# Weight-preparation stage: the down projection goes through the same two-level mix as gate and up, the first mix is redistributed between engines, the outer passes start earlier, and the FFN input split is done per token tile

A Trainium2 kernel in raw Bass, reviewed for correctness before it was run.

## The reference

~~~python
import numpy as np
import jax
import jax.numpy as jnp
def _softmax(x, axis=-1):
    return jax.nn.softmax(x, axis=axis)
def _gelu(x):
    return jax.nn.gelu(x, approximate=True)
def _silu(x):
    return jax.nn.silu(x)
def _sigmoid(x):
    return jax.nn.sigmoid(x)
def _layernorm(x, axis=-1, eps=1e-05):
    m = jnp.mean(x, axis=axis, keepdims=True)
    v = jnp.var(x, axis=axis, keepdims=True)
    return (x - m) / jnp.sqrt(v + eps)
def _scatter_add(tgt, idx, src, axis=0):
    return tgt.at[idx].add(src)
def _segment_sum(src, seg, n):
    return jax.ops.segment_sum(src, seg, n)
kernel_name = 'mk_seq_postln_d1_jaxref_r4_9e5422'
def setup_inputs(seed: int=0):
    np.random.seed(seed)
    _w = jnp.asarray
    def _L0_attn_setup():
        import jax, jax.numpy as jnp
        import numpy as np
        D_MODEL = 512
        H = 16
        HKV = 4
        DS = 32
        DG = 32
        DV = 64
        B, T = (2, 1024)
        MB = 64
        LW = 256
        ROPE_BASE = 10000.0
        NEG_INF = -1000000000.0
        def _rope(x, pos, base):
            d = x.shape[-1]
            inv_freq = 1.0 / base ** (jnp.arange(0, d, 2, dtype=jnp.float32) / d)
            ang = pos.astype(jnp.float32)[:, None] * inv_freq
            cos, sin = (jnp.cos(ang), jnp.sin(ang))
            x1, x2 = jnp.split(x, 2, axis=-1)
            return jnp.concatenate([x1 * cos - x2 * sin, x2 * cos + x1 * sin], axis=-1)
        key = jax.random.key(seed)
        ks = jax.random.split(key, 8)
        w = lambda k, sh: jax.random.normal(k, sh, jnp.float32) * 0.02
        return {'x': jax.random.normal(ks[0], (B, T, D_MODEL), jnp.float32), 'Wq_sem': w(ks[1], (D_MODEL, H * DS)), 'Wk_sem': w(ks[2], (D_MODEL, HKV * DS)), 'Wq_geo': w(ks[3], (D_MODEL, H * DG)), 'Wk_geo': w(ks[4], (D_MODEL, HKV * DG)), 'Wv': w(ks[5], (D_MODEL, HKV * DV)), 'Wo': w(ks[6], (H * DV, D_MODEL)), 'logit_scale': jnp.zeros((H,), jnp.float32)}
    _L0_attn_in = _L0_attn_setup()
    def _L0_ffn_setup():
        import jax, jax.numpy as jnp
        import numpy as np
        HIDDEN = 512
        INTER = 2048
        SCALE = 64.0
        def fwht(x):
            orig_shape = x.shape
            n = orig_shape[-1]
            x = x.reshape(-1, n)
            h = 1
            while h < n:
                x = x.reshape(-1, n // (2 * h), 2, h)
                a, b = (x[:, :, 0, :], x[:, :, 1, :])
                x = jnp.stack([a + b, a - b], axis=2).reshape(-1, n)
                h *= 2
            return (x / jnp.sqrt(jnp.asarray(n, x.dtype))).reshape(orig_shape)
        key = jax.random.key(seed)
        ks = jax.random.split(key, 8)
        inp = jax.random.normal(ks[0], (4, 512, HIDDEN), dtype=jnp.float32)
        SU_ug = jnp.where(jax.random.bernoulli(ks[1], 0.5, (HIDDEN,)), 1.0, -1.0).astype(jnp.float32)
        SU_dp = jnp.where(jax.random.bernoulli(ks[2], 0.5, (INTER,)), 1.0, -1.0).astype(jnp.float32)
        Wscale_ug = jax.random.uniform(ks[3], (2 * INTER,), jnp.float32, 0.5, 1.5)
        Wscale_dp = jax.random.uniform(ks[4], (HIDDEN,), jnp.float32, 0.5, 1.5)
        W_up = jax.random.normal(ks[5], (INTER, HIDDEN), dtype=jnp.float32) * 0.02
        W_gate = jax.random.normal(ks[6], (INTER, HIDDEN), dtype=jnp.float32) * 0.02
        W_down = jax.random.normal(ks[7], (HIDDEN, INTER), dtype=jnp.float32) * 0.02
        return {'input': inp, 'SU_ug': SU_ug, 'SU_dp': SU_dp, 'Wscale_ug': Wscale_ug, 'Wscale_dp': Wscale_dp, 'W_up': W_up, 'W_gate': W_gate, 'W_down': W_down}
    _L0_ffn_in = _L0_ffn_setup()
    _d = {'L0_attn_x': _L0_attn_in['x'], 'L0_attn_Wq_sem': _L0_attn_in['Wq_sem'], 'L0_attn_Wk_sem': _L0_attn_in['Wk_sem'], 'L0_attn_Wq_geo': _L0_attn_in['Wq_geo'], 'L0_attn_Wk_geo': _L0_attn_in['Wk_geo'], 'L0_attn_Wv': _L0_attn_in['Wv'], 'L0_attn_Wo': _L0_attn_in['Wo'], 'L0_attn_logit_scale': _L0_attn_in['logit_scale'], 'L0_ffn_SU_ug': _L0_ffn_in['SU_ug'], 'L0_ffn_SU_dp': _L0_ffn_in['SU_dp'], 'L0_ffn_Wscale_ug': _L0_ffn_in['Wscale_ug'], 'L0_ffn_Wscale_dp': _L0_ffn_in['Wscale_dp'], 'L0_ffn_W_up': _L0_ffn_in['W_up'], 'L0_ffn_W_gate': _L0_ffn_in['W_gate'], 'L0_ffn_W_down': _L0_ffn_in['W_down']}
    _x0 = _d['L0_attn_x']
    _d['L0_attn_x'] = jax.random.normal(jax.random.fold_in(jax.random.key(seed), 1), (4, 1024, 512), dtype=_x0.dtype)
    del _x0
    return _d
def reference(L0_attn_x, L0_attn_Wq_sem, L0_attn_Wk_sem, L0_attn_Wq_geo, L0_attn_Wk_geo, L0_attn_Wv, L0_attn_Wo, L0_attn_logit_scale, L0_ffn_SU_ug, L0_ffn_SU_dp, L0_ffn_Wscale_ug, L0_ffn_Wscale_dp, L0_ffn_W_up, L0_ffn_W_gate, L0_ffn_W_down):
    def _L0_attn_ref(x, Wq_sem, Wk_sem, Wq_geo, Wk_geo, Wv, Wo, logit_scale):
        import jax, jax.numpy as jnp
        import numpy as np
        D_MODEL = 512
        H = 16
        HKV = 4
        DS = 32
        DG = 32
        DV = 64
        B, T = (2, 1024)
        MB = 64
        LW = 256
        ROPE_BASE = 10000.0
        NEG_INF = -1000000000.0
        def _rope(x, pos, base):
            d = x.shape[-1]
            inv_freq = 1.0 / base ** (jnp.arange(0, d, 2, dtype=jnp.float32) / d)
            ang = pos.astype(jnp.float32)[:, None] * inv_freq
            cos, sin = (jnp.cos(ang), jnp.sin(ang))
            x1, x2 = jnp.split(x, 2, axis=-1)
            return jnp.concatenate([x1 * cos - x2 * sin, x2 * cos + x1 * sin], axis=-1)
        Bq, Tq = (x.shape[0], x.shape[1])
        split = lambda y, h, d: y.reshape(Bq, Tq, h, d).transpose(0, 2, 1, 3)
        q_sem = split(x @ Wq_sem, H, DS)
        k_sem = split(x @ Wk_sem, HKV, DS)
        q_geo = split(x @ Wq_geo, H, DG)
        k_geo = split(x @ Wk_geo, HKV, DG)
        v = split(x @ Wv, HKV, DV)
        pos = jnp.arange(Tq)
        q_geo = _rope(q_geo, pos, ROPE_BASE)
        k_geo = _rope(k_geo, pos, ROPE_BASE)
        remote = Tq - LW
        nblk = remote // MB
        pool = lambda a: jnp.concatenate([a[:, :, :remote].reshape(Bq, HKV, nblk, MB, a.shape[-1]).mean(axis=3), a[:, :, remote:]], axis=2)
        k_sem2, k_geo2, v2 = (pool(k_sem), pool(k_geo), pool(v))
        k_pos = jnp.concatenate([jnp.arange(nblk) * MB + (MB - 1), jnp.arange(remote, Tq)])
        rep = lambda a: jnp.repeat(a, H // HKV, axis=1)
        k_sem2, k_geo2, v2 = (rep(k_sem2), rep(k_geo2), rep(v2))
        scores = jnp.einsum('bhqd,bhkd->bhqk', q_sem, k_sem2) * (1.0 / jnp.sqrt(float(DS))) + jnp.einsum('bhqd,bhkd->bhqk', q_geo, k_geo2) * (1.0 / jnp.sqrt(float(DG)))
        scores = scores * jnp.exp(logit_scale)[None, :, None, None]
        mask = k_pos[None, :] <= pos[:, None]
        scores = jnp.where(mask[None, None], scores, NEG_INF)
        probs = jax.nn.softmax(scores, axis=-1)
        out = jnp.einsum('bhqk,bhkd->bhqd', probs, v2)
        out = out.transpose(0, 2, 1, 3).reshape(Bq, Tq, H * DV)
        return out @ Wo
    def _L0_ffn_ref(input, SU_ug, SU_dp, Wscale_ug, Wscale_dp, W_up, W_gate, W_down):
        import jax, jax.numpy as jnp
        import numpy as np
        HIDDEN = 512
        INTER = 2048
        SCALE = 64.0
        def fwht(x):
            orig_shape = x.shape
            n = orig_shape[-1]
            x = x.reshape(-1, n)
            h = 1
            while h < n:
                x = x.reshape(-1, n // (2 * h), 2, h)
                a, b = (x[:, :, 0, :], x[:, :, 1, :])
                x = jnp.stack([a + b, a - b], axis=2).reshape(-1, n)
                h *= 2
            return (x / jnp.sqrt(jnp.asarray(n, x.dtype))).reshape(orig_shape)
        n = SU_ug.shape[0]
        x = input.reshape(-1, n)
        x = fwht(x * SU_ug) / SCALE
        x_up = x @ W_up.T * (Wscale_ug[:INTER] * SCALE)
        x_gate = x @ W_gate.T * (Wscale_ug[INTER:] * SCALE)
        x = jax.nn.silu(x_gate) * x_up
        x = fwht(x * SU_dp) / SCALE
        x = x @ W_down.T * (Wscale_dp * SCALE)
        return x.reshape(input.shape)
    x = L0_attn_x
    x = _layernorm(x + _L0_attn_ref(x, L0_attn_Wq_sem, L0_attn_Wk_sem, L0_attn_Wq_geo, L0_attn_Wk_geo, L0_attn_Wv, L0_attn_Wo, L0_attn_logit_scale), axis=-1)
    x = _layernorm(x + _L0_ffn_ref(x, L0_ffn_SU_ug, L0_ffn_SU_dp, L0_ffn_Wscale_ug, L0_ffn_Wscale_dp, L0_ffn_W_up, L0_ffn_W_gate, L0_ffn_W_down), axis=-1)
    return x
_drawn_inputs = setup_inputs
def setup_inputs(seed=0):
    import zlib
    import numpy as np
    out = dict(_drawn_inputs(seed))
    spreads = {'L0_attn_logit_scale': (0.0, 2.0)}
    factors = {'L0_attn_Wq_sem': 8.0, 'L0_attn_Wk_sem': 8.0, 'L0_attn_Wq_geo': 8.0, 'L0_attn_Wk_geo': 8.0}
    for name, (base, spread) in spreads.items():
        noise = np.random.default_rng([zlib.crc32(name.encode()), seed]).standard_normal(out[name].shape)
        drawn = base * np.exp(spread * noise) if base else spread * noise
        out[name] = jnp.asarray(drawn.astype(out[name].dtype))
    for name, factor in factors.items():
        out[name] = (out[name] * factor).astype(out[name].dtype)
    return out
~~~

## The kernel before

This version passed the check below.

Parts that the change does not touch are left out, as marked.

~~~python
from contextlib import ExitStack
import concourse.bass as bass
from concourse import mybir
F32 = mybir.dt.float32
F32R = mybir.dt.float32r
ACT = mybir.ActivationFunctionType
ALU = mybir.AluOpType
AX = mybir.AxisListType
P = 128
B, T, D = 4, 1024, 512
H, HKV, DS, DG, DV = 16, 4, 32, 32, 64
REP = H // HKV
MB, LW = 64, 256
REMOTE = T - LW
NB = REMOTE // MB
NK = NB + 1
HALF = DG // 2
INTER = 2048
DC = D // P
IC = INTER // P
RT = REMOTE // P
LT = LW // P
TILES = RT + LT
QB = 256
RB = REMOTE // QB
NEG = -1.0e9
EPS = 1e-5
KEYS = NB + LW
HK = H // 2 * NK
HB = H // 2 * NB
FB = 512
FBLK = B * T // FB
FT = FB // P
class Signal:
    def __init__(self, ctx, nc, name, per):
        self.sem, self.per = ctx.enter_context(nc.semaphore(name)), per
# ... lines 37 to 40 left out
def tools(nc, ctx, sems, tag):
    def sb(name, shape, dt=F32):
        return ctx.enter_context(nc.sbuf_tensor(f"{tag}_{name}", shape, dt))
    def ps(name, shape):
        return ctx.enter_context(nc.psum_tensor(f"{tag}_{name}", shape, F32))
    def signal(name, per):
        return Signal(sems, nc, f"{tag}_{name}", per)
    def sem(name):
        return sems.enter_context(nc.semaphore(f"{tag}_{name}"))
# ... lines 50 to 59 left out
def attention_block(nc, sems, io, x1_dram, x1t_dram):
    ctx = ExitStack()
    with ctx:
# ... lines 63 to 110 left out
        VB = 2 * 4 * QB
# ... lines 112 to 169 left out
        NPT = [HKV * (tt + 1) for tt in range(LT)]
# ... lines 171 to 219 left out
        def _(pool):
# ... lines 221 to 230 left out
            def inverse_deviation(b, t):
                pool.wait_ge(*bn_s.now(b, 2 * t + 2))
                pool.wait_ge(*(normed.now(b, t - 1) if t >= 2 else normed.last(b, TILES - 1 + t)))
                r, m = rstd[:, t % 2, 0:1], rstd[:, t % 2, 1:2]
                pool.tensor_tensor(r, mv[:, t % 2, 1:2], power[:, 1:2], ALU.add).then_inc(var_s.sem, 1)
                pool.wait_ge(*var_s.now(b, t + 1))
                pool.tensor_tensor(r, r, power[:, 0:1], ALU.pow).then_inc(pow_s.sem, 1)
# ... lines 238 to 241 left out
            def split_x(b, n):
                pool.wait_ge(*xs_hi_s.now(b, n + 1))
                pool.tensor_tensor(xs_lo[:, n % 2, :, :], xt[:, :, n * QB:(n + 1) * QB],
                                   xs_hi[:, n % 2, :, :].bitcast(F32), ALU.subtract).then_inc(xs_lo_s.sem, 1)
            def normalise(b, tt, p):
                keys = NB + P * (tt + 1)
# ... lines 248 to 264 left out
        def _(act):
            prime(act, xs_hi_s, krot_sem, v_hi_s, kp_s, kt_hi_s, vb_hi_s, m_s, vwo_hi_s, exp_s, pt_hi_s, x1t_s,
                  qsem_s, qt_hi_s, lexp, tp_hi_s, o_hi_s, normed)
            for c in range(DC):
                act.dma_start(wq_raw[c], io["wq"][:, c, :]).then_inc(wq_in[c], 16)
            act.wait_ge(ls_in, 16)
            act.activation(scales[:, :], scales[:, :], ACT.Exp).then_inc(scale_exp, 1)
            def round_wo(c):
                act.wait_ge(wo_in[c], 16)
                act.activation(wo_hi[:, c, :], wo_raw[c], ACT.Copy).then_inc(wo_hi_s, 1)
            for c in range(DC):
                round_wo(c)
                act.wait_ge(wq_scaled, 3 * c + 3)
                act.activation(wq_hi[:, c, :], wq_raw[c], ACT.Copy).then_inc(wq_hi_s, 1)
            for c in range(DC, 8):
                round_wo(c)
            def split_x(b, n):
# ... lines 282 to 284 left out
                else:
                    act.wait_ge(*qg_ps.now(b, n - 1))
                act.activation(xs_hi[:, n % 2, :, :], xt[:, :, n * QB:(n + 1) * QB], ACT.Copy).then_inc(xs_hi_s.sem, 1)
            def pooled_hi(b, t):
                act.wait_ge(*pt_ps.now(b, t + 1))
                act.wait_ge(*(out_ps.now(b, t) if t else out_ps.last(b, TILES)))
                act.activation(pt_hi[:, :, :], mid[0:HK, 1, 0:2 * P].rearrange("p (a q) -> p a q", a=2), ACT.Copy).then_inc(pt_hi_s.sem, 1)
            def scale_x1(b, t):
                act.wait_ge(*rstd_s.now(b, 2 * t + 2))
                act.activation(x1[:, t % 2, :], x1[:, t % 2, :], ACT.Identity, bias=rstd[:, t % 2, 1:2],
                               scale=rstd[:, t % 2, 0:1]).then_inc(normed.sem, 1)
            def x1t_copy(b, t):
                act.wait_ge(*x1t_ps.now(b, t + 1))
                act.wait_ge(*(x1t_out[t % 2].now(b, 16 * (t // 2)) if t >= 2 else x1t_out[t % 2].last(b, 16 * (TILES // 2))))
                act.activation(x1t[:, t % 2, :], (tr if t < RT else acc)[:, :], ACT.Copy).then_inc(x1t_s.sem, 1)
            def plain_queries(b, tt):
                act.wait_ge(*qp_ps.now(b, 2 * tt + 1))
# ... lines 302 to 306 left out
            def transposed_queries(b, tt):
                act.wait_ge(*qt_ps.now(b, tt + 1))
                act.wait_ge(*out_ps.last(b, TILES))
                act.activation(q_hi[tt], flat(big[:, 0:2, :]).rearrange("p (c q) -> p c q", q=P), ACT.Copy).then_inc(qt_hi_s.sem, 1)
            with act.Fori(0, B) as b:
                split_x(b, 0)
# ... lines 313 to 316 left out
                act.wait_ge(wo_lo_s, 8)
                act.activation(krot[:, :, :, 0:DS], big[:, 2:4, 128:256].rearrange("p t (g e) -> p t g e", g=HKV), ACT.Copy).then_inc(krot_sem.sem, 1)
                act.activation(v_hi[:, :, :], big[:, 2:4, 256:512], ACT.Copy).then_inc(v_hi_s.sem, 1)
                act.wait_ge(*kp_ps.now(b, 1))
                act.wait_ge(*ktr_ps.last(b, 1))
                act.activation(kp[:, 128:512], acc[0:NK, 128:512], ACT.Copy).then_inc(kp_s.sem, 1)
                act.activation(kp[0:NB, 0:128], acc[0:NB, 0:128], ACT.Copy).then_inc(kp_s.sem, 1)
                act.wait_ge(*klt_ps.now(b, 1))
                act.wait_ge(*ls_ps.last(b, 8 * LT))
# ... lines 326 to 335 left out
                act.wait_ge(*vbd_s.now(b, 2))
                act.activation(vb_hi, vbd, ACT.Copy).then_inc(vb_hi_s.sem, 1)
                act.wait_ge(*m_ps.now(b, 1))
                act.activation(m_sb[:, :, :].rearrange("p (u v) n -> p u (v n)", u=2), mid[:, :, 0:2 * H * NB], ACT.Copy).then_inc(m_s.sem, 1)
                for a in range(2):
                    act.wait_ge(*vwo_ps.now(b, a + 1))
                    act.activation(vwo_hi[:, a, :], (acc, tr)[a][0:HK, :], ACT.Copy).then_inc(vwo_hi_s.sem, 1)
                split_x(b, 3)
                for t in range(RT + 3):
# ... lines 345 to 358 left out
                for tt in range(LT):
                    t = RT + tt
                    keys = NB + P * (tt + 1)
                    for g in range(HKV + 2):
                        if g >= 2:
                            for k in range(tt + 1):
                                n = (g - 2) * (tt + 1) + k
                                act.wait_ge(*tp_ps.now(b, n0 + n + 1))
                                act.wait_ge(*(pv_ps.now(b, n0 + n - 1) if tt or n >= 2 else vwo_ps.now(b, 2)))
                                act.activation(tp_hi[:, n % 2, :], mid[:, n % 2, :], ACT.Copy).then_inc(tp_hi_s.sem, 1)
                        if g < HKV:
                            for p in (2 * g, 2 * g + 1):
# ... lines 371 to 375 left out
                        if g >= 2:
# ... lines 377 to 379 left out
                            r, c = slice(64 * (g % 2), 64 * (g % 2) + 64), 4 * ((g - 2) // 2)
                            act.activation(qo_hi[r, c:c + 4, :].rearrange("p j q -> p (j q)"), tr[r, :], ACT.Copy).then_inc(o_hi_s.sem, 1)
                        if tt == 1 and g == 3:
                            scale_x1(b, t - 1)
# ... lines 384 to 390 left out
        def _(dve):
# ... lines 392 to 402 left out
            def lower_wq(c):
                dve.wait_ge(wq_hi_s, c + 1)
                dve.tensor_tensor(wq_lo[:, c, :], wq_raw[c], wq_hi[:, c, :].bitcast(F32), ALU.subtract).then_inc(wq_lo_s, 1)
            for c in range(DC):
                dve.wait_ge(wq_in[c], 16)
# ... lines 408 to 418 left out
            def pooled_lo(b, t):
                dve.wait_ge(*pt_hi_s.now(b, t + 1))
                dve.tensor_tensor(pt_lo[:, :, :], mid[0:HK, 1, 0:2 * P].rearrange("p (a q) -> p a q", a=2),
                                  pt_hi[:, :, :].bitcast(F32), ALU.subtract).then_inc(pt_lo_s.sem, 1)
            def rotate(b, sig, k, in1, in2, cos, sin, out1, out2, u, v):
                dve.tensor_tensor(u, in1, cos, ALU.mult).then_inc(sig.sem, 1)
                dve.tensor_tensor(v, in2, sin, ALU.mult).then_inc(sig.sem, 1)
                dve.wait_ge(*sig.now(b, k + 2))
                dve.tensor_tensor(out1, u, v, ALU.subtract).then_inc(sig.sem, 1)
                dve.wait_ge(*sig.now(b, k + 3))
                dve.tensor_tensor(u, in2, cos, ALU.mult).then_inc(sig.sem, 1)
                dve.tensor_tensor(v, in1, sin, ALU.mult).then_inc(sig.sem, 1)
                dve.wait_ge(*sig.now(b, k + 5))
                dve.tensor_tensor(out2, u, v, ALU.add).then_inc(sig.sem, 1)
            def residual(b, t):
                dve.wait_ge(*out_ps.now(b, t + 1))
                dve.wait_ge(*xn_in[t % 2].now(b, 16 * (t // 2 + 1)))
                dve.wait_ge(*(x1_out[t % 2].now(b, 16 * (t // 2)) if t >= 2 else x1_out[t % 2].last(b, 16 * (TILES // 2))))
                dve.wait_ge(*(x1t_ps.now(b, t - 1) if t >= 2 else x1t_ps.last(b, TILES - 1 + t)))
                dve.tensor_tensor(x1[:, t % 2, :], acc[:, :], xn[:, t % 2, :], ALU.add).then_inc(added.sem, 1)
                dve.wait_ge(*added.now(b, t + 1))
                dve.bn_stats(bn[:, t % 2, :], x1[:, t % 2, :]).then_inc(bn_s.sem, 1)
# ... lines 441 to 443 left out
            with dve.Fori(0, B) as b:
                dve.wait_ge(*xt_in.now(b, 16))
                dve.wait_ge(*kp_ps.last(b, 1))
                for c, (c0, c1, n) in enumerate(((0, REMOTE, NB), (REMOTE, T, 1))):
                    dve.tensor_reduce(xpool[:, :, NB * c:NB * c + n], xt[:, :, c0:c1].rearrange("p c (n m) -> p c n m", n=n),
                                      AX.X, ALU.add).then_inc(xsum.sem, 1)
                dve.wait_ge(*xsum.now(b, 2))
                dve.tensor_scalar(xpool[:, :, 0:NB], xpool[:, :, 0:NB], 1.0 / MB, None, ALU.mult).then_inc(xpool_s.sem, 1)
# ... lines 452 to 461 left out
                rotate(b, krope, 6, r2(0), r2(64), bc(rope[:, RT:TILES, 0, :], 2, HKV), bc(rope[:, RT:TILES, 1, :], 2, HKV),
                       krot[:, :, :, DS:DS + HALF], krot[:, :, :, DS + HALF:DS + DG], u2(kt1), u2(kt2))
                dve.tensor_tensor(v_lo[:, :, :], big[:, 2:4, 256:512], v_hi[:, :, :].bitcast(F32), ALU.subtract).then_inc(v_lo_s.sem, 1)
                dve.wait_ge(wo_lo_s, 8)
                dve.wait_ge(*kp_s.now(b, 2))
# ... lines 467 to 508 left out
                dve.wait_ge(*vb_hi_s.now(b, 1))
                dve.tensor_tensor(vb_lo, vbd, vb_hi.bitcast(F32), ALU.subtract).then_inc(vb_lo_s.sem, 1)
                rotate_queries(1)
                for a in range(2):
                    dve.wait_ge(*vwo_hi_s.now(b, a + 1))
                    dve.tensor_tensor(vwo_lo[:, a, :], (acc, tr)[a][0:HK, :], vwo_hi[:, a, :].bitcast(F32), ALU.subtract).then_inc(vwo_lo_s.sem, 1)
                def softmax_in(t):
                    s3 = sm[:, t % 2, :].rearrange("p (h k) -> p h k", h=H)
# ... lines 517 to 519 left out
                    if t == 0:
                        dve.tensor_tensor(s3, s_in, bc(keep[:, t, :], 1, H), ALU.mult).then_inc(masked.sem, 1)
                        dve.wait_ge(*masked.now(b, 1))
                        s_in = s3
                    dve.tensor_tensor(s3, s_in, bc(hide[:, t, :], 1, H), ALU.add).then_inc(masked.sem, 1)
                    dve.wait_ge(*masked.now(b, t + 2))
                    dve.tensor_reduce(stat[:, t % 2, 0, :], s3, AX.X, ALU.max).then_inc(shifted.sem, 1)
                    dve.wait_ge(*shifted.now(b, 2 * t + 1))
                    dve.wait_ge(*(pt_ps.now(b, t - 1) if t >= 2 else pt_ps.last(b, TILES - 1 + t)))
                    dve.tensor_tensor(s3, s3, bc(stat[:, t % 2, 0, :], 2, NB), ALU.subtract).then_inc(shifted.sem, 1)
                def softmax_out(t):
                    p3 = pr[:, t % 2, :, 0:NB]
                    dve.wait_ge(*exp_s.now(b, t + 1))
                    dve.tensor_reduce(stat[:, t % 2, 1, :], p3, AX.X, ALU.add).then_inc(summed.sem, 1)
                    dve.wait_ge(*summed.now(b, 3 * t + 1))
                    dve.tensor_scalar(stat[:, t % 2, 2, :], stat[:, t % 2, 1, :], spread[:, t:t + 1], None, ALU.mult).then_inc(summed.sem, 1)
# ... lines 536 to 541 left out
                def rotate_local(tt):
# ... lines 543 to 555 left out
                    dve.tensor_tensor(q_out(DS)[:, 0], parts(lt1, 0), parts(lt2, 0), ALU.subtract)
                    dve.tensor_tensor(q_out(DS)[:, 1], parts(lt1, 1), parts(lt2, 1), ALU.subtract).then_inc(lrope.sem, 1)
                    dve.wait_ge(*lrope.now(b, 6 * tt + 3))
                    dve.tensor_tensor(head(lt1[:, :]), in2, cos, ALU.mult).then_inc(lrope.sem, 1)
                    dve.tensor_tensor(head(lt2[:, :]), in1, sin, ALU.mult).then_inc(lrope.sem, 1)
                    dve.wait_ge(*lrope.now(b, 6 * tt + 5))
                    dve.tensor_tensor(q_out(DS + HALF)[:, 0], parts(lt1, 0), parts(lt2, 0), ALU.add)
                    dve.tensor_tensor(q_out(DS + HALF)[:, 1], parts(lt1, 1), parts(lt2, 1), ALU.add).then_inc(lrope.sem, 1)
                def transposed_queries(tt):
                    dve.wait_ge(*qt_hi_s.now(b, tt + 1))
                    dve.tensor_tensor(q_lo[tt], flat(big[:, 0:2, :]).rearrange("p (c q) -> p c q", q=P), q_hi[tt].bitcast(F32),
                                      ALU.subtract).then_inc(qt_lo_s.sem, 1)
                for t in range(RT + 3):
                    if t == 1:
# ... lines 570 to 583 left out
                for tt in range(LT):
                    t = RT + tt
                    keys = NB + P * (tt + 1)
                    for g in range(HKV + 2):
                        if g >= 2:
                            for k in range(tt + 1):
                                n = (g - 2) * (tt + 1) + k
                                dve.wait_ge(*tp_hi_s.now(b, n0 + n + 1))
                                dve.tensor_tensor(tp_lo[:, n % 2, :], mid[:, n % 2, :], tp_hi[:, n % 2, :].bitcast(F32), ALU.subtract).then_inc(tp_lo_s.sem, 1)
                        if 1 <= g <= HKV:
                            for p in (2 * g - 2, 2 * g - 1):
                                dve.wait_ge(*lexp.now(b, 8 * tt + p + 1))
                                dve.reciprocal(stat[:, tt, 3, 2 * p:2 * p + 2], stat[:, tt, 1, 2 * p:2 * p + 2]).then_inc(lrecip.sem, 1)
                        if g < HKV:
                            for p in (2 * g, 2 * g + 1):
                                dve.wait_ge(*ls_ps.now(b, 8 * tt + p + 1))
                                m = 2 * ((p + 1) % 2)
                                pair = big[:, m:m + 2, :]
                                dve.tensor_tensor(pair[:, :, keys - P:keys], pair[:, :, keys - P:keys], bc(causal, 1, 2), ALU.add).then_inc(lmasked.sem, 1)
                                dve.wait_ge(*lmasked.now(b, 8 * tt + p + 1))
                                dve.tensor_reduce(stat[:, tt, 0, 2 * p:2 * p + 2], pair[:, :, 0:keys], AX.X, ALU.max, negate=True).then_inc(lmax.sem, 1)
                        if g >= 2:
                            dve.wait_ge(*o_hi_s.now(b, HKV * tt + g - 1))
                            r, c = slice(64 * (g % 2), 64 * (g % 2) + 64), 4 * ((g - 2) // 2)
                            v = lambda q: q[r, c:c + 4, :].rearrange("p j q -> p (j q)")
                            dve.tensor_tensor(v(qo_lo), tr[r, :], v(qo_hi).bitcast(F32), ALU.subtract).then_inc(o_lo_s.sem, 1)
                        if tt == 1 and g == 2:
                            residual(b, t - 1)
# ... lines 612 to 825 left out
def weights_block(nc, sems, io, x1t_dram, ctx):
    keep, _, _, _ = tools(nc, ctx, sems, "w")
    wg, wu, wd = keep("wg", [P, DC, INTER]), keep("wu", [P, DC, INTER]), keep("wd", [P, IC, D])
    ug_scale = keep("ug_scale", [P, 2, IC])
    xraw = keep("xraw", [P, FT, DC, P])
    inner = ExitStack()
    with inner:
        sb, ps, _, sem = tools(nc, inner, sems, "wp")
        had = sb("had", [P, 2, P])
        hr = sb("hr", [P, 2, P], F32R)
        su = sb("su", [P, DC])
        sd = sb("sd", [P, IC])
        dps = sb("dps", [P, D])
        stage, mixed = sb("stage", [P, 2, 4, 512]), sb("mixed", [P, 2, 4, 512])
        dn = sb("dn", [P, IC, D])
        hi, lo = sb("hi", [P, 2, 4, 512], F32R), sb("lo", [P, 2, 4, 512], F32R)
        out = ps("out", [P, 8, 512])
        had_in, hr_s, sc_in, sc_s, dn_in = (sem(n) for n in ("had_in", "hr_s", "sc_in", "sc_s", "dn_in"))
        outer_low, outer_s = sem("outer_low"), sem("outer_s")
        piece_in, mix_s, hi_s, lo_s, mm_s = [sem(f"piece_in{i}") for i in range(2)], sem("mix_s"), sem("hi_s"), sem("lo_s"), sem("mm_s")
        ev_gu_s, ev_d_s, x_pre = sem("ev_gu_s"), sem("ev_d_s"), sem("x_pre")
        pieces = [("g", n) for n in range(4)] + [("u", n) for n in range(4)] + [("d", n) for n in range(4)]
        GU = 8
        block = inner.enter_context(nc.Block())
        @block.sync
        def _(sp):
            def load(i):
                if i >= 2:
                    sp.wait_ge(mix_s, i - 1)
                m, n = pieces[i]
                sp.dma_start(stage[:, i % 2, :, :], io["wg" if m == "g" else "wu"][:, :, 512 * n:512 * n + 512]).then_inc(piece_in[i % 2], 16)
            def load_down(n):
                sp.dma_start(dn[:, 4 * n:4 * n + 4, :], io["wd"][:, 4 * n:4 * n + 4, :]).then_inc(dn_in, 16)
            load(0)
            sp.dma_start(had[:, :, :], io["had"]).then_inc(had_in, 16)
            load(1)
            for t, n in ((su, "su"), (sd, "sd"), (dps, "dps"), (ug_scale, "ug_scale")):
                sp.dma_start(t[:], io[n]).then_inc(sc_in, 16)
            for n in range(4):
                load_down(n)
                load(2 + n)
            load(6)
            load(7)
            sp.dma_start(xraw[:, :, :, :], x1t_dram[0]).then_inc(x_pre, 16)
            sp.wait_ge(x_pre, 16)
        @block.gpsimd
        def _(pool):
            for i in range(GU):
                pool.wait_ge(piece_in[i % 2], 16 * (i // 2 + 1))
                if i >= 2:
                    pool.wait_ge(lo_s, i - 1)
                x = stage[:, i % 2, :, :]
                pool.tensor_tensor(mixed[:, i % 2, 0:2, :], x[:, 0:2, :], x[:, 2:4, :], ALU.add)
                pool.tensor_tensor(mixed[:, i % 2, 2:4, :], x[:, 0:2, :], x[:, 2:4, :], ALU.subtract).then_inc(mix_s, 1)
        def source(i):
            return mixed[:, i % 2, :, :] if i < GU else dn[:, 4 * (i - GU):4 * (i - GU) + 4, :]
        @block.scalar
        def _(act):
            act.wait_ge(had_in, 16)
            act.activation(hr[:, :, :], had[:, :, :], ACT.Copy).then_inc(hr_s, 1)
            act.wait_ge(sc_in, 64)
            def evacuate(i):
                m, n = pieces[i]
                for c in range(4):
                    act.wait_ge(mm_s, 4 * i + c + 1)
                    dst = (wg if m == "g" else wu)[:, c, 512 * n:512 * n + 512]
                    act.activation(dst, out[:, (4 * i + c) % 8, :], ACT.Identity, scale=su[:, c:c + 1]).then_inc(ev_gu_s, 1)
            for i in range(len(pieces)):
                if i < GU:
                    act.wait_ge(mix_s, i + 1)
                else:
                    act.wait_ge(outer_s, 1)
                if i >= 2:
                    act.wait_ge(mm_s, 4 * (i - 1))
                act.activation(hi[:, i % 2, :, :], source(i), ACT.Copy).then_inc(hi_s, 1)
                if 1 <= i <= GU:
                    evacuate(i - 1)
        @block.vector
        def _(dve):
            dve.wait_ge(sc_in, 64)
            dve.tensor_scalar(ug_scale[:, :, :], ug_scale[:, :, :], float(D) ** -0.5, None, ALU.mult).then_inc(sc_s, 1)
            dve.tensor_scalar(dps[:, :], dps[:, :], float(INTER) ** -0.5, None, ALU.mult).then_inc(sc_s, 1)
            def outer(k):
                v = lambda t, a: t[:, :, :].rearrange("p (g c) n -> p g (c n)", g=4)[:, a, :]
                if k == 0:
                    dve.wait_ge(dn_in, 64)
                if k == 4:
                    dve.wait_ge(outer_low, 1)
                src, dst = (dn, wd) if k < 4 else (wd, dn)
                x, y, d, op = (((0, 2, 0, ALU.add), (0, 2, 2, ALU.subtract), (1, 3, 1, ALU.add), (1, 3, 3, ALU.subtract))
                               if k < 4 else
                               ((0, 1, 0, ALU.add), (0, 1, 1, ALU.subtract), (2, 3, 2, ALU.add), (2, 3, 3, ALU.subtract)))[k % 4]
                i = dve.tensor_tensor(v(dst, d), v(src, x), v(src, y), op)
                if k == 3:
                    i.then_inc(outer_low, 1)
                if k == 7:
                    i.then_inc(outer_s, 1)
            def evacuate(i):
                for c in range(4):
                    dve.wait_ge(mm_s, 4 * i + c + 1)
                    k = 4 * (i - GU) + c
                    dve.scalar_tensor_tensor(wd[:, k, :], out[:, (4 * i + c) % 8, :], sd[:, k:k + 1], dps[:, :], ALU.mult, ALU.mult).then_inc(ev_d_s, 1)
            dve.wait_ge(sc_s, 2)
            for i in range(len(pieces)):
                dve.wait_ge(hi_s, i + 1)
                if i >= 2:
                    dve.wait_ge(mm_s, 4 * (i - 1))
                if i == GU:
                    dve.wait_ge(outer_s, 1)
                dve.tensor_tensor(lo[:, i % 2, :, :], source(i), hi[:, i % 2, :, :].bitcast(F32), ALU.subtract).then_inc(lo_s, 1)
                if GU // 2 <= i < GU:
                    outer(2 * i - GU)
                    outer(2 * i - GU + 1)
                if i > GU:
                    evacuate(i - 1)
            evacuate(len(pieces) - 1)
        @block.tensor
        def _(pe):
            pe.wait_ge(hr_s, 1)
            for i in range(len(pieces)):
                pe.wait_ge(lo_s, i + 1)
                for c in range(4):
                    if i >= 2:
                        pe.wait_ge(*((ev_gu_s, 4 * (i - 2) + c + 1) if i - 2 < GU else (ev_d_s, 4 * (i - 2 - GU) + c + 1)))
                    chunks = range(4) if i >= GU else (c & 2, (c & 2) + 1)
                    for s in chunks:
                        sign = bin(c & s & (3 if i >= GU else 1)).count("1") % 2
                        bank = out[:, (4 * i + c) % 8, :]
                        pe.matmul(bank, hr[:, sign, :], hi[:, i % 2, s, :], start=(s == chunks[0]), stop=False)
                        j = pe.matmul(bank, hr[:, sign, :], lo[:, i % 2, s, :], start=False, stop=(s == chunks[-1]))
                    j.then_inc(mm_s, 1)
    return wg, wu, wd, ug_scale, xraw
def ffn_block(nc, sems, x1_dram, x1t_dram, out_dram, wg, wu, wd, ug_scale, xraw):
    ctx = ExitStack()
    with ctx:
        sb, ps, signal, sem = tools(nc, ctx, sems, "ff")
        gu_hi = [sb(f"gu_hi{i}", [P, 2, DC, P], F32R) for i in range(2)]
        gu_lo = [sb(f"gu_lo{i}", [P, 2, DC, P], F32R) for i in range(2)]
        d_hi = [sb(f"d_hi{i}", [P, D], F32R) for i in range(2)]
        d_lo = [sb(f"d_lo{i}", [P, D], F32R) for i in range(2)]
        x_hi = [sb(f"x_hi{i}", [P, DC, FB], F32R) for i in range(2)]
        x_lo = [sb(f"x_lo{i}", [P, DC, FB], F32R) for i in range(2)]
        sg, hf = [sb(f"sg{i}", [P, FB]) for i in range(2)], [sb(f"hf{i}", [P, FB]) for i in range(2)]
        h_hi = [sb(f"h_hi{i}", [P, FB], F32R) for i in range(2)]
        h_lo = [sb(f"h_lo{i}", [P, FB], F32R) for i in range(2)]
        y = sb("y", [P, FT, D])
        bn, mv, power = sb("bn", [P, FT, 6]), sb("mv", [P, FT, 2]), sb("power", [P, 3, FT])
        rstd = sb("rstd", [P, 2, FT])
        acc = ps("acc", [P, FT, 512])
        g_ps, u_ps = ps("g_ps", [P, 512]), ps("u_ps", [P, 512])
        gate_s, up_s, down_s = signal("gate_s", 1), signal("up_s", 1), signal("down_s", 1)
        silu_s, prod_s, h_hi_s, h_lo_s = signal("silu_s", 1), signal("prod_s", 1), signal("h_hi_s", 1), signal("h_lo_s", 1)
        gu_hi_s, gu_lo_s, d_hi_s, d_lo_s = signal("gu_hi_s", 1), signal("gu_lo_s", 1), signal("d_hi_s", 1), signal("d_lo_s", 1)
        xraw_in, x1_in, x_hi_s, x_lo_s = signal("xraw_in", 16), signal("x1_in", 16), signal("x_hi_s", 1), signal("x_lo_s", 1)
        added, bn_s, var_s, pow_s = signal("added", FT), signal("bn_s", 2 * FT), signal("var_s", 1), signal("pow_s", 1)
        rstd_s, normed, stored = signal("rstd_s", 2), signal("normed", 1), signal("stored", 16)
        power_set, dve_past = sem("power_set"), sem("dve_past")
        def prime(eng, *signals):
            for s in signals:
                eng.sem_inc(s.sem, s.per)
        def blocks(eng, body):
            body(0, 0, True, False)
            with eng.Fori(0, FBLK // 2 - 1) as pair:
                body(pair * 2 + 1, 1, False, False)
                body(pair * 2 + 2, 0, False, False)
            body(FBLK - 1, 1, False, True)
        def steps(eng, step):
            for i in (1, 2, 3):
                step(i, i % 2, False)
            with eng.Fori(0, (IC - 6) // 2) as j:
                step(j * 2 + 4, 0, False)
                step(j * 2 + 5, 1, False)
            step(IC - 2, 0, False)
            step(IC - 1, 1, False)
            step(IC, 0, True)
        block = ctx.enter_context(nc.Block())
        @block.sync
        def _(sp):
            prime(sp, xraw_in, x1_in, stored)
            def load(blk):
                sp.wait_ge(*x_lo_s.last(blk, 1))
                sp.wait_ge(*x_hi_s.last(blk, 1))
                sp.dma_start(xraw[:, :, :, :], x1t_dram[blk]).then_inc(xraw_in.sem, 16)
            def store(blk):
                sp.wait_ge(*normed.now(blk, 1))
                sp.dma_start(out_dram[blk], y[:, :, :]).then_inc(stored.sem, 16)
            def body(blk, parity, first, last):
                if not last:
                    load(blk + 1)
                if not first:
                    store(blk - 1)
                sp.wait_ge(*stored.last(blk, 16))
                sp.dma_start(y[:, :, :], x1_dram[blk]).then_inc(x1_in.sem, 16)
            sp.sem_inc(xraw_in.sem, 16)
            blocks(sp, body)
            store(FBLK - 1)
            sp.wait_ge(*stored.now(FBLK - 1, 16))
        @block.gpsimd
        def _(pool):
# ... lines 1025 to 1028 left out
            with pool.Fori(0, FBLK) as blk:
                pool.wait_ge(*bn_s.now(blk, 2 * FT))
                pool.wait_ge(*normed.last(blk, 1))
                r, m = rstd[:, 0, :], rstd[:, 1, :]
                pool.tensor_tensor(r, mv[:, :, 1], power[:, 1, :], ALU.add).then_inc(var_s.sem, 1)
                pool.tensor_tensor(m, mv[:, :, 0], power[:, 2, :], ALU.mult).then_inc(rstd_s.sem, 1)
                pool.wait_ge(*var_s.now(blk, 1))
                pool.tensor_tensor(r, r, power[:, 0, :], ALU.pow).then_inc(pow_s.sem, 1)
                pool.wait_ge(*pow_s.now(blk, 1))
                pool.wait_ge(*rstd_s.now(blk, 1))
                pool.tensor_tensor(m, m, r, ALU.mult).then_inc(rstd_s.sem, 1)
        def gate_up_chunk(w, i):
            return w[:, :, bass.ds(i * P, P)]
        @block.scalar
        def _(act):
            prime(act, silu_s, h_hi_s, gu_hi_s, d_hi_s, x_hi_s, normed)
            def split_x(blk, p):
                act.wait_ge(*xraw_in.now(blk, 16))
                act.activation(x_hi[p][:, :, :].rearrange("p c (t q) -> p t c q", t=FT), xraw[:, :, :, :], ACT.Copy).then_inc(x_hi_s.sem, 1)
            def split_gu(s, i, q):
                act.wait_ge(up_s.sem, s)
                act.activation(gu_hi[q][:, 0, :, :], gate_up_chunk(wg, i), ACT.Copy)
                act.activation(gu_hi[q][:, 1, :, :], gate_up_chunk(wu, i), ACT.Copy).then_inc(gu_hi_s.sem, 1)
            def chunk_work(s, i, q):
                act.wait_ge(*gate_s.now(s, 1))
                if not isinstance(s, int) or s > 0:
                    act.wait_ge(prod_s.sem, s)
                act.activation(sg[q][:, :], g_ps[:, :], ACT.Silu, scale=ug_scale[:, 1, bass.ds(i, 1)]).then_inc(silu_s.sem, 1)
                if not isinstance(s, int) or s > 0:
                    act.wait_ge(down_s.sem, s)
                act.activation(d_hi[q][:, :], wd[:, bass.ds(i, 1), :].rearrange("p a n -> p (a n)"), ACT.Copy).then_inc(d_hi_s.sem, 1)
            def round_h(s, q):
                act.wait_ge(*prod_s.now(s, 1))
                act.activation(h_hi[q][:, :], hf[q][:, :], ACT.Copy).then_inc(h_hi_s.sem, 1)
            def normalise(blk):
                act.wait_ge(*rstd_s.now(blk, 2))
# ... lines 1065 to 1086 left out
                    if isinstance(i, int) and i == IC - 2 and not last:
                        split_x(blk + 1, 1 - parity)
                steps(act, step)
            split_x(0, 0)
            act.activation(gu_hi[0][:, 0, :, :], wg[:, :, 0:P], ACT.Copy)
            act.activation(gu_hi[0][:, 1, :, :], wu[:, :, 0:P], ACT.Copy).then_inc(gu_hi_s.sem, 1)
            chunk_work(0, 0, 0)
            split_gu(1, 1, 1)
            round_h(0, 0)
            blocks(act, body)
            normalise(FBLK - 1)
        @block.vector
        def _(dve):
            prime(dve, prod_s, h_lo_s, gu_lo_s, d_lo_s, x_lo_s, added, bn_s)
            def split_x(blk, p):
                dve.wait_ge(*x_hi_s.now(blk, 1))
                v = lambda t: t[:, :, :].rearrange("p c (t q) -> p t c q", t=FT)
                for t in range(FT):
                    i = dve.tensor_tensor(v(x_lo[p])[:, t], xraw[:, t, :, :], v(x_hi[p])[:, t].bitcast(F32), ALU.subtract)
                i.then_inc(x_lo_s.sem, 1)
            def split_gu(s, i, q):
                dve.wait_ge(*gu_hi_s.now(s, 1))
                dve.tensor_tensor(gu_lo[q][:, 0, :, :], gate_up_chunk(wg, i), gu_hi[q][:, 0, :, :].bitcast(F32), ALU.subtract)
                dve.tensor_tensor(gu_lo[q][:, 1, :, :], gate_up_chunk(wu, i), gu_hi[q][:, 1, :, :].bitcast(F32), ALU.subtract).then_inc(gu_lo_s.sem, 1)
            def chunk_work(s, i, q):
                dve.wait_ge(*d_hi_s.now(s, 1))
                dve.tensor_tensor(d_lo[q][:, :], wd[:, bass.ds(i, 1), :].rearrange("p a n -> p (a n)"), d_hi[q][:, :].bitcast(F32),
                                  ALU.subtract).then_inc(d_lo_s.sem, 1)
                dve.wait_ge(*up_s.now(s, 1))
                dve.wait_ge(*silu_s.now(s, 1))
                dve.scalar_tensor_tensor(hf[q][:, :], u_ps[:, :], ug_scale[:, 0, bass.ds(i, 1)], sg[q][:, :], ALU.mult, ALU.mult).then_inc(prod_s.sem, 1)
            def lower_h(s, q):
                dve.wait_ge(*h_hi_s.now(s, 1))
                dve.wait_ge(*prod_s.now(s, 1))
                dve.tensor_tensor(h_lo[q][:, :], hf[q][:, :], h_hi[q][:, :].bitcast(F32), ALU.subtract).then_inc(h_lo_s.sem, 1)
            def residual(blk):
                dve.wait_ge(*x1_in.now(blk, 16))
                for t in range(FT):
                    dve.wait_ge(down_s.sem, (blk + 1) * IC + 1)
                    dve.tensor_tensor(y[:, t, :], acc[:, t, :], y[:, t, :], ALU.add).then_inc(added.sem, 1)
            def statistics(blk):
                dve.wait_ge(*rstd_s.last(blk, 2))
                for t in range(FT):
                    dve.wait_ge(*added.now(blk, t + 1))
                    dve.bn_stats(bn[:, t, :], y[:, t, :]).then_inc(bn_s.sem, 1)
                dve.wait_ge(*bn_s.now(blk, FT))
                dve.sem_inc(dve_past, 1)
                for t in range(FT):
# ... lines 1135 to 1161 left out
        def _(pe):
# ... lines 1163 to 1178 left out
            def body(blk, parity, first, last):
                def step(i, q, wrap):
                    s = blk * IC + i
                    if wrap:
                        if not last:
                            pe.wait_ge(*x_lo_s.now(blk + 1, 1))
                            gate_up(s, q, 1 - parity)
                        down(s - 1, 1 - q, False, True)
# ... lines 1187 to 1189 left out
                    if start:
                        pe.wait_ge(*added.last(blk, FT))
                    down(s - 1, 1 - q, start, False)
                steps(pe, step)
            pe.wait_ge(*x_lo_s.now(0, 1))
            gate_up(0, 0, 0)
            blocks(pe, body)
def layer_kernel(nc, io, out):
    x1_dram = nc.dram_tensor("x1_scratch", [B * T, D], F32, kind="Internal").ap()
    x1t_dram = nc.dram_tensor("x1t_scratch", [B * TILES, P, D], F32, kind="Internal").ap()
    io["x"] = io["x"].rearrange("b (t p) d -> b t p d", p=P)
    sems = ExitStack()
    with sems:
        whole_layer(nc, sems, io, x1_dram, x1t_dram, out)
def whole_layer(nc, sems, io, x1_dram, x1t_dram, out):
    attention_block(nc, sems, io, x1_dram.rearrange("(b t p) d -> b t p d", t=TILES, p=P),
                    x1t_dram.rearrange("(b t) p d -> b t p d", t=TILES))
# ... lines 1207 to 1212 left out
def shape_tables():
# ... lines 1214 to 1232 left out
    return {"ident": np.eye(P, dtype=f), "cos_t": np.tile(cos[:REMOTE].T, (P // HALF, 1)), "sin_t": np.tile(sin[:REMOTE].T, (P // HALF, 1)),
            "rope": rope, "small": small, "had": np.stack([had, -had], 1)}
def kernel(**inputs):
# ... lines 1236 to 1261 left out
    io = {n[3:]: nc.dram_tensor(n, v.shape, mybir.dt.from_np(v.dtype), kind="ExternalInput").ap() for n, v in arrays.items()}
    out = nc.dram_tensor("out", (B, T, D), F32, kind="ExternalOutput").ap()
# ... lines 1264 to 1266 left out
~~~

## The change

The change shortens the weight-preparation phase. Down-projection pieces now go through the Pool add/subtract mix like the gate and up pieces, so every output bank needs two chunk products instead of four. The first piece's mix is shared, with Pool adding and the Vector engine subtracting. The outer Hadamard passes start earlier on down-weight loads that arrive on two semaphores. In the FFN block the input's high-part rounding is signalled per token tile, so the Vector engine can subtract tile by tile.

~~~diff
--- before.py
+++ after.py
@@ -839,11 +839,12 @@
         stage, mixed = sb("stage", [P, 2, 4, 512]), sb("mixed", [P, 2, 4, 512])
         dn = sb("dn", [P, IC, D])
         hi, lo = sb("hi", [P, 2, 4, 512], F32R), sb("lo", [P, 2, 4, 512], F32R)
         out = ps("out", [P, 8, 512])
-        had_in, hr_s, sc_in, sc_s, dn_in = (sem(n) for n in ("had_in", "hr_s", "sc_in", "sc_s", "dn_in"))
+        had_in, hr_s, sc_in, sc_s, sub_s = (sem(n) for n in ("had_in", "hr_s", "sc_in", "sc_s", "sub_s"))
         outer_low, outer_s = sem("outer_low"), sem("outer_s")
         piece_in, mix_s, hi_s, lo_s, mm_s = [sem(f"piece_in{i}") for i in range(2)], sem("mix_s"), sem("hi_s"), sem("lo_s"), sem("mm_s")
+        dn_in = [sem(f"dn_in{i}") for i in range(2)]
         ev_gu_s, ev_d_s, x_pre = sem("ev_gu_s"), sem("ev_d_s"), sem("x_pre")
         pieces = [("g", n) for n in range(4)] + [("u", n) for n in range(4)] + [("d", n) for n in range(4)]
         GU = 8
         block = inner.enter_context(nc.Block())
@@ -854,32 +855,39 @@
                     sp.wait_ge(mix_s, i - 1)
                 m, n = pieces[i]
                 sp.dma_start(stage[:, i % 2, :, :], io["wg" if m == "g" else "wu"][:, :, 512 * n:512 * n + 512]).then_inc(piece_in[i % 2], 16)
             def load_down(n):
-                sp.dma_start(dn[:, 4 * n:4 * n + 4, :], io["wd"][:, 4 * n:4 * n + 4, :]).then_inc(dn_in, 16)
+                sp.dma_start(dn[:, 4 * n:4 * n + 4, :], io["wd"][:, 4 * n:4 * n + 4, :]).then_inc(dn_in[n % 2], 16)
             load(0)
             sp.dma_start(had[:, :, :], io["had"]).then_inc(had_in, 16)
             load(1)
             for t, n in ((su, "su"), (sd, "sd"), (dps, "dps"), (ug_scale, "ug_scale")):
                 sp.dma_start(t[:], io[n]).then_inc(sc_in, 16)
-            for n in range(4):
-                load_down(n)
-                load(2 + n)
-            load(6)
-            load(7)
+            load_down(0)
+            load_down(2)
+            load(2)
+            load_down(1)
+            load(3)
+            load_down(3)
+            for i in range(4, GU):
+                load(i)
             sp.dma_start(xraw[:, :, :, :], x1t_dram[0]).then_inc(x_pre, 16)
             sp.wait_ge(x_pre, 16)
         @block.gpsimd
         def _(pool):
-            for i in range(GU):
-                pool.wait_ge(piece_in[i % 2], 16 * (i // 2 + 1))
+            for i in range(len(pieces)):
+                if i < GU:
+                    pool.wait_ge(piece_in[i % 2], 16 * (i // 2 + 1))
+                    x = stage[:, i % 2, :, :]
+                else:
+                    pool.wait_ge(outer_s, 1)
+                    x = dn[:, 4 * (i - GU):4 * (i - GU) + 4, :]
                 if i >= 2:
                     pool.wait_ge(lo_s, i - 1)
-                x = stage[:, i % 2, :, :]
-                pool.tensor_tensor(mixed[:, i % 2, 0:2, :], x[:, 0:2, :], x[:, 2:4, :], ALU.add)
-                pool.tensor_tensor(mixed[:, i % 2, 2:4, :], x[:, 0:2, :], x[:, 2:4, :], ALU.subtract).then_inc(mix_s, 1)
-        def source(i):
-            return mixed[:, i % 2, :, :] if i < GU else dn[:, 4 * (i - GU):4 * (i - GU) + 4, :]
+                j = pool.tensor_tensor(mixed[:, i % 2, 0:2, :], x[:, 0:2, :], x[:, 2:4, :], ALU.add)
+                if i:
+                    j = pool.tensor_tensor(mixed[:, i % 2, 2:4, :], x[:, 0:2, :], x[:, 2:4, :], ALU.subtract)
+                j.then_inc(mix_s, 1)
         @block.scalar
         def _(act):
             act.wait_ge(had_in, 16)
             act.activation(hr[:, :, :], had[:, :, :], ACT.Copy).then_inc(hr_s, 1)
@@ -890,26 +898,27 @@
                     act.wait_ge(mm_s, 4 * i + c + 1)
                     dst = (wg if m == "g" else wu)[:, c, 512 * n:512 * n + 512]
                     act.activation(dst, out[:, (4 * i + c) % 8, :], ACT.Identity, scale=su[:, c:c + 1]).then_inc(ev_gu_s, 1)
             for i in range(len(pieces)):
-                if i < GU:
-                    act.wait_ge(mix_s, i + 1)
-                else:
-                    act.wait_ge(outer_s, 1)
+                act.wait_ge(mix_s, i + 1)
+                if i == 0:
+                    act.wait_ge(sub_s, 1)
                 if i >= 2:
                     act.wait_ge(mm_s, 4 * (i - 1))
-                act.activation(hi[:, i % 2, :, :], source(i), ACT.Copy).then_inc(hi_s, 1)
+                act.activation(hi[:, i % 2, :, :], mixed[:, i % 2, :, :], ACT.Copy).then_inc(hi_s, 1)
                 if 1 <= i <= GU:
                     evacuate(i - 1)
         @block.vector
         def _(dve):
+            dve.wait_ge(piece_in[0], 16)
+            dve.tensor_tensor(mixed[:, 0, 2:4, :], stage[:, 0, 0:2, :], stage[:, 0, 2:4, :], ALU.subtract).then_inc(sub_s, 1)
             dve.wait_ge(sc_in, 64)
             dve.tensor_scalar(ug_scale[:, :, :], ug_scale[:, :, :], float(D) ** -0.5, None, ALU.mult).then_inc(sc_s, 1)
             dve.tensor_scalar(dps[:, :], dps[:, :], float(INTER) ** -0.5, None, ALU.mult).then_inc(sc_s, 1)
             def outer(k):
                 v = lambda t, a: t[:, :, :].rearrange("p (g c) n -> p g (c n)", g=4)[:, a, :]
-                if k == 0:
-                    dve.wait_ge(dn_in, 64)
+                if k in (0, 2):
+                    dve.wait_ge(dn_in[k // 2], 32)
                 if k == 4:
                     dve.wait_ge(outer_low, 1)
                 src, dst = (dn, wd) if k < 4 else (wd, dn)
                 x, y, d, op = (((0, 2, 0, ALU.add), (0, 2, 2, ALU.subtract), (1, 3, 1, ALU.add), (1, 3, 3, ALU.subtract))
@@ -929,14 +938,13 @@
             for i in range(len(pieces)):
                 dve.wait_ge(hi_s, i + 1)
                 if i >= 2:
                     dve.wait_ge(mm_s, 4 * (i - 1))
-                if i == GU:
-                    dve.wait_ge(outer_s, 1)
-                dve.tensor_tensor(lo[:, i % 2, :, :], source(i), hi[:, i % 2, :, :].bitcast(F32), ALU.subtract).then_inc(lo_s, 1)
-                if GU // 2 <= i < GU:
-                    outer(2 * i - GU)
-                    outer(2 * i - GU + 1)
+                dve.tensor_tensor(lo[:, i % 2, :, :], mixed[:, i % 2, :, :], hi[:, i % 2, :, :].bitcast(F32), ALU.subtract).then_inc(lo_s, 1)
+                if 1 <= i < GU:
+                    outer(i - 1)
+                if i == GU - 1:
+                    outer(i)
                 if i > GU:
                     evacuate(i - 1)
             evacuate(len(pieces) - 1)
         @block.tensor
@@ -946,14 +954,13 @@
                 pe.wait_ge(lo_s, i + 1)
                 for c in range(4):
                     if i >= 2:
                         pe.wait_ge(*((ev_gu_s, 4 * (i - 2) + c + 1) if i - 2 < GU else (ev_d_s, 4 * (i - 2 - GU) + c + 1)))
-                    chunks = range(4) if i >= GU else (c & 2, (c & 2) + 1)
-                    for s in chunks:
-                        sign = bin(c & s & (3 if i >= GU else 1)).count("1") % 2
-                        bank = out[:, (4 * i + c) % 8, :]
-                        pe.matmul(bank, hr[:, sign, :], hi[:, i % 2, s, :], start=(s == chunks[0]), stop=False)
-                        j = pe.matmul(bank, hr[:, sign, :], lo[:, i % 2, s, :], start=False, stop=(s == chunks[-1]))
+                    bank = out[:, (4 * i + c) % 8, :]
+                    for low in range(2):
+                        s, sign = (c & 2) + low, c & low
+                        pe.matmul(bank, hr[:, sign, :], hi[:, i % 2, s, :], start=(low == 0), stop=False)
+                        j = pe.matmul(bank, hr[:, sign, :], lo[:, i % 2, s, :], start=False, stop=(low == 1))
                     j.then_inc(mm_s, 1)
     return wg, wu, wd, ug_scale, xraw
 def ffn_block(nc, sems, x1_dram, x1t_dram, out_dram, wg, wu, wd, ug_scale, xraw):
     ctx = ExitStack()
@@ -975,9 +982,9 @@
         g_ps, u_ps = ps("g_ps", [P, 512]), ps("u_ps", [P, 512])
         gate_s, up_s, down_s = signal("gate_s", 1), signal("up_s", 1), signal("down_s", 1)
         silu_s, prod_s, h_hi_s, h_lo_s = signal("silu_s", 1), signal("prod_s", 1), signal("h_hi_s", 1), signal("h_lo_s", 1)
         gu_hi_s, gu_lo_s, d_hi_s, d_lo_s = signal("gu_hi_s", 1), signal("gu_lo_s", 1), signal("d_hi_s", 1), signal("d_lo_s", 1)
-        xraw_in, x1_in, x_hi_s, x_lo_s = signal("xraw_in", 16), signal("x1_in", 16), signal("x_hi_s", 1), signal("x_lo_s", 1)
+        xraw_in, x1_in, x_hi_s, x_lo_s = signal("xraw_in", 16), signal("x1_in", 16), signal("x_hi_s", FT), signal("x_lo_s", 1)
         added, bn_s, var_s, pow_s = signal("added", FT), signal("bn_s", 2 * FT), signal("var_s", 1), signal("pow_s", 1)
         rstd_s, normed, stored = signal("rstd_s", 2), signal("normed", 1), signal("stored", 16)
         power_set, dve_past = sem("power_set"), sem("dve_past")
         def prime(eng, *signals):
@@ -1003,9 +1010,9 @@
         def _(sp):
             prime(sp, xraw_in, x1_in, stored)
             def load(blk):
                 sp.wait_ge(*x_lo_s.last(blk, 1))
-                sp.wait_ge(*x_hi_s.last(blk, 1))
+                sp.wait_ge(*x_hi_s.last(blk, FT))
                 sp.dma_start(xraw[:, :, :, :], x1t_dram[blk]).then_inc(xraw_in.sem, 16)
             def store(blk):
                 sp.wait_ge(*normed.now(blk, 1))
                 sp.dma_start(out_dram[blk], y[:, :, :]).then_inc(stored.sem, 16)
@@ -1043,9 +1050,10 @@
         def _(act):
             prime(act, silu_s, h_hi_s, gu_hi_s, d_hi_s, x_hi_s, normed)
             def split_x(blk, p):
                 act.wait_ge(*xraw_in.now(blk, 16))
-                act.activation(x_hi[p][:, :, :].rearrange("p c (t q) -> p t c q", t=FT), xraw[:, :, :, :], ACT.Copy).then_inc(x_hi_s.sem, 1)
+                for t in range(FT):
+                    act.activation(x_hi[p][:, :, P * t:P * t + P], xraw[:, t, :, :], ACT.Copy).then_inc(x_hi_s.sem, 1)
             def split_gu(s, i, q):
                 act.wait_ge(up_s.sem, s)
                 act.activation(gu_hi[q][:, 0, :, :], gate_up_chunk(wg, i), ACT.Copy)
                 act.activation(gu_hi[q][:, 1, :, :], gate_up_chunk(wu, i), ACT.Copy).then_inc(gu_hi_s.sem, 1)
@@ -1098,12 +1106,12 @@
         @block.vector
         def _(dve):
             prime(dve, prod_s, h_lo_s, gu_lo_s, d_lo_s, x_lo_s, added, bn_s)
             def split_x(blk, p):
-                dve.wait_ge(*x_hi_s.now(blk, 1))
-                v = lambda t: t[:, :, :].rearrange("p c (t q) -> p t c q", t=FT)
                 for t in range(FT):
-                    i = dve.tensor_tensor(v(x_lo[p])[:, t], xraw[:, t, :, :], v(x_hi[p])[:, t].bitcast(F32), ALU.subtract)
+                    dve.wait_ge(*x_hi_s.now(blk, t + 1))
+                    k = slice(P * t, P * t + P)
+                    i = dve.tensor_tensor(x_lo[p][:, :, k], xraw[:, t, :, :], x_hi[p][:, :, k].bitcast(F32), ALU.subtract)
                 i.then_inc(x_lo_s.sem, 1)
             def split_gu(s, i, q):
                 dve.wait_ge(*gu_hi_s.now(s, 1))
                 dve.tensor_tensor(gu_lo[q][:, 0, :, :], gate_up_chunk(wg, i), gu_hi[q][:, 0, :, :].bitcast(F32), ALU.subtract)
~~~

## The check

The check is the build for the chip, then a run in the instruction-level simulator with its race detector on. The run must end, and the outputs must be finite and agree with the reference within bounds. The ways it can end:

A. it passes
B. a data race: two accesses to the same memory (SBUF, PSUM or DRAM) that nothing orders, a PSUM bank conflict among them
C. a semaphore race: a wait that different increments can meet, or an increment or clear that is not ordered with a wait and can change what the wait sees
D. deadlock or hang: instructions wait on each other for ever, whether the build finds the cycle, the simulator stops, or the run times out
E. NaN or inf turns up in an output or on the way
F. wrong values: finite, but they differ from the reference by more than the check allows
G. a read of memory that was never written or still holds another tile's data, or an access out of bounds
H. the build refuses the kernel: no space, an operand or instruction that the hardware rules do not allow, or a check of the builder such as low-precision accumulation
I. the chip stops the program with an error

## The review, before the run

**Least trusted place: `stage[:, 0]` between piece 0 and piece 2.**

Before the change, Pool was the only reader of `stage`. `load(i)` guards slot reuse with `sp.wait_ge(mix_s, i - 1)`, which said that both halves of piece i-2 had been read.

Now piece 0 has two readers. Pool does the add and raises `mix_s`, because `if i:` skips its subtract. The Vector engine does `dve.tensor_tensor(mixed[:, 0, 2:4, :], stage[:, 0, 0:2, :], stage[:, 0, 2:4, :], ALU.subtract).then_inc(sub_s, 1)`.

The only wait on `sub_s` is on ScalarE: `if i == 0: act.wait_ge(sub_s, 1)`. `load(2)` overwrites `stage[:, 0]` after `mix_s >= 1`, which covers Pool's add alone.

Looking for an indirect edge:
- Before `load(2)`, SP issues `load(0)`, had, `load(1)`, the four scalar loads, `load_down(0)` and `load_down(2)`, with no other wait.
- Pool's first increment follows only `piece_in[0] >= 16`.
- The chain `sub_s` → `hi_s` → `lo_s` → Pool reaches `mix_s` only at its third increment, which `load(4)` waits for.

So nothing orders the Vector read before the DMA write. Timing may hide it, but the Trainium skill's SBUF page says a two-input Vector op and a Pool op that reads SBUF exclude each other on the shared port. If Pool wins, the subtract may start only about when `mix_s` rises. The two 1 MiB down loads ahead of `load(2)` delay it but order nothing. A happens-before detector should report a read/write race. The missing line is a wait on `sub_s` before `load(2)`.

**Checked and found safe**
- `piece_in[0]`: the Vector wait for 16 can be met only by `load(0)`. `load(2)` is issued after Pool has seen the full 16.
- `mixed[:, 0]`: ScalarE waits for both writers. The Vector `lo` follows through `hi_s`, and Pool's rewrite for piece 2 waits `lo_s >= 1`.
- `dn_in`: groups 0 and 2 count to 32 on one semaphore, 1 and 3 on the other. `outer(0)` and `outer(2)` wait for 32, the full total, so no partial count is trusted.
- No SP deadlock: `load_down(3)` sits behind `load(3)`, which needs `mix_s >= 2`. Pool's first two trips need no Vector work.
- Outer passes: trips 1 to 7 run k = 0 to 6, and trip 7 also runs k = 7. `outer_low` separates k = 3 from k = 4, and `outer_s` releases Pool for pieces 8 to 11.
- Pieces 8 to 11: Pool reads `dn` after `outer_s`, and nothing writes `dn` later. `mixed` reuse waits `lo_s >= i - 1`.
- Evacuation: PE piece 9 needs `ev_gu_s` up to 32, which ScalarE reaches after `hi(8)`. Piece 10 needs `ev_d_s`, which the Vector engine raises in trip 9. No cycle.
- Signs: mixed chunks are x0+x2, x1+x3, x0-x2, x1-x3. With `s = (c & 2) + low` and `sign = c & low`, row 3 gives x0-x1-x2+x3, which is the old four-chunk Hadamard row. `start` and `stop` fall on the first and last of four matmuls.
- FFN `x_hi_s`: `per` is `FT`, and priming uses `s.per`. There are four increments per block. The Vector engine waits `now(blk, t + 1)`, and SP waits `last(blk, FT)` before overwriting `xraw`.
- FFN shapes: `x_hi[p][:, :, P*t:P*t+P]` and `xraw[:, t, :, :]` are both [P, DC, P], the old layout cut by t.
- Space: no tile was added, only two semaphores net.
- Numerics: the down path gains one fp32 add or subtract before the high/low split, as gate and up already have.

Chances: A 6%, B 84%, C 4%, D 1%, E 0.5%, F 2%, G 1%, H 1%, I 0.5%.

Forecast: B

## The result

The version failed with a data race.

~~~text
RaceCondition: Single-core race (core 0)
WRITE(wp_stage) without proper synchronization with prior op READ(wp_stage) which is DVE instruction #903, but this WRITE is only synchronized with DVE instructions through #902. The current op is SDMA packets on HWDGE queue of SP (qSPDynamicHW) engines 0,1,2,3,4,5,6,7,8,9,10,11,12,13,14,15 (#122 on engine 0).
Prior Instruction I-2802 : DVE TensorTensor wait:S[wp_piece_in0]>=16 out=[dt.float32@wp_mixed_set+1024:[[4096, 128], [1, 1024]]] in=[dt.float32@wp_stage_set:[[4096, 128], [1, 1024]], dt.float32@wp_stage_set+1024:[[4096, 128], [1, 1024]]] op=AluOpType.subtract  update:S[wp_sub_s]++1
Current Instruction I-2633 :  SP DMACopy wait:S[wp_mix_s]>=1 out=[dt.float32@wp_stage_set:[[4096, 128], [512, 4], [1, 512]]] in=[dt.float32@in_wg_set+1024:[[2048, 512], [1, 1], [1, 512]]] queue=qSPDynamicHW mode=Copy oob_is_err=True cce_op=AluOpType.bypass single_packet=False ant_dge_precooked=False  update:S[wp_piece_in0]+=16
~~~

## The repair

A later version passed the same check. Against the failing version:

~~~diff
--- before.py
+++ after.py
@@ -847,18 +847,20 @@
         ev_gu_s, ev_d_s, x_pre = sem("ev_gu_s"), sem("ev_d_s"), sem("x_pre")
         pieces = [("g", n) for n in range(4)] + [("u", n) for n in range(4)] + [("d", n) for n in range(4)]
         GU = 8
         block = inner.enter_context(nc.Block())
         @block.sync
         def _(sp):
             def load(i):
                 if i >= 2:
                     sp.wait_ge(mix_s, i - 1)
+                if i == 2:
+                    sp.wait_ge(sub_s, 1)
                 m, n = pieces[i]
                 sp.dma_start(stage[:, i % 2, :, :], io["wg" if m == "g" else "wu"][:, :, 512 * n:512 * n + 512]).then_inc(piece_in[i % 2], 16)
             def load_down(n):
                 sp.dma_start(dn[:, 4 * n:4 * n + 4, :], io["wd"][:, 4 * n:4 * n + 4, :]).then_inc(dn_in[n % 2], 16)
             load(0)
             sp.dma_start(had[:, :, :], io["had"]).then_inc(had_in, 16)
             load(1)
             for t, n in ((su, "su"), (sd, "sd"), (dps, "dps"), (ug_scale, "ug_scale")):
                 sp.dma_start(t[:], io[n]).then_inc(sc_in, 16)
~~~

## Why

**The fault.** In the passing version, Pool was the only reader of `stage`, and it raised `mix_s` once per piece, after both halves. In SP's `load(i)`, `sp.wait_ge(mix_s, i - 1)` was therefore enough to reuse the slot.

The change split piece 0 between two engines. Pool skips its subtract through `if i:` and raises `mix_s` after the add alone. The Vector engine does the subtract, `dve.tensor_tensor(mixed[:, 0, 2:4, :], stage[:, 0, 0:2, :], stage[:, 0, 2:4, :], ALU.subtract).then_inc(sub_s, 1)`. The guard in `load` was left as it was.

**Order of events.**
1. `load(0)` fills `stage[:, 0]` and brings `piece_in[0]` to 16. Pool's add and the Vector subtract may both start.
2. Pool finishes the add, and `mix_s` becomes 1.
3. SP reaches `load(2)`. Its guard is `mix_s >= 1`, which is met, and it issues a write over all of `stage[:, 0]`.
4. The subtract may still be reading that slot. Its own increment is on `sub_s`, and only ScalarE waits for that.

The indirect chain comes too late. From `sub_s` it goes to `hi_s`, to `lo_s`, to Pool's third trip, and so to the third increment of `mix_s`. The first load to wait for that value is `load(4)`.

**The message.** The DMA waits on `S[wp_mix_s]>=1`, which is `i - 1` for i = 2. Its source starts at `in_wg_set+1024`, and 512 * 2 = 1024, the third gate piece. Its destination starts at the base of `wp_stage_set` and covers four rows of 512, so it is slot 0. The prior operation is the Vector subtract that raises `wp_sub_s`. The DMA is ordered with Vector instructions only through #902, and the read is #903.

**The repair.** The two lines `if i == 2:` and `sp.wait_ge(sub_s, 1)` are the whole repair. The Vector instruction raises `sub_s` when it completes, and SP now waits for it before issuing the write. With `mix_s >= 1` still in front, both readers of piece 0 are covered. This is a cure: it adds the missing edge from reader to writer.

It closes no cycle, because the subtract waits only for `load(0)`, which precedes `load(2)` in SP's order. Only i = 2 needs it: in every later piece Pool does both halves. `load(3)` writes slot 1, which the Vector engine never reads. Nothing else in the shown hunk changes. The repaired version passed the check, so no other fault the check can see on this run remains.

**Not settled.** The report shows that no ordering existed. It does not show whether the DMA's bytes overlapped the read in time, or whether the unrepaired version's values would have been wrong. Which instruction #902 is cannot be read from the message.

## On a chip

It could do harm: if the DMA lands while the subtract is still reading, rows of the third gate piece enter piece 0's difference, and the wrong values end in `wg[:, 2:4, 0:512]`. This rests on the code, which leaves the two unordered, and on the Trainium skill's architecture page, which calls unsynchronised concurrent access to the same memory a real hazard. Whether the two down-weight loads queued ahead always give the subtract enough time is not shown by any run.

## The review in hindsight

The forecast and the cause were right. The deciding step was to ask who reads `stage` now and what each reader signals. The review noted that `load(2)` waits for `mix_s >= 1`, "which covers Pool's add alone", and that "The only wait on `sub_s` is on ScalarE".

It then followed the indirect chain with numbers and found that it reaches `mix_s` only at the third increment, two loads too late. That step turned a suspicion into a forecast. The missing line it named, a wait on `sub_s` before `load(2)`, is the line the repair added.

Its remark on the shared port shows how the subtract might run late, but the finding did not need it, and no run confirmed such timing.

## What to carry to other kernels

When part of an operation moves to another engine, list the readers of its source buffer again, and check that whoever refills the buffer waits for each of them. A semaphore that used to mean "the buffer has been read" may now mean only "one reader is done". Guarding the consumer of the result does not by itself guard the source. Follow any indirect chain by its counts, since an edge that arrives one increment late orders nothing for the earlier write.
